# A change to a kernel

A Trainium2 kernel in raw Bass. Each change is traced through the code before it is run; then its result is given, and at the end why.

## The inputs

The reference program's inputs, by name, type and shape:

~~~text
L0_attn_x: float32 [16, 1024, 256]
L0_attn_W_omega: float32 [256, 256]
L0_attn_b_omega: float32 [256]
L0_attn_log_scale: float32 [256]
L0_attn_ln_gamma: float32 [1024]
L0_attn_ln_beta: float32 [1024]
L0_attn_W1: float32 [512, 1024]
L0_attn_b1: float32 [512]
L0_attn_W2: float32 [256, 512]
L0_attn_b2: float32 [256]
L0_ffn_W1: float32 [1024, 256]
L0_ffn_b1: float32 [1024]
L0_ffn_W2: float32 [256, 1024]
L0_ffn_b2: float32 [256]
~~~

## The kernel

This version passes the check below. Parts that the changes do not touch are left out, as marked.

~~~python
from contextlib import ExitStack
import concourse.bass as bass
from concourse import mybir
ALU = mybir.AluOpType
ACT = mybir.ActivationFunctionType
AX = mybir.AxisListType
F32 = mybir.dt.float32
F16 = mybir.dt.float16
BF16 = mybir.dt.bfloat16
U32 = mybir.dt.uint32
ABSMAX = bass.bass_isa.ReduceOp.absmax
P = 128
EPS = 1e-5
PI = 3.141592653589793
LN_SCALE = 512.0
SQUARE_SCALE = 1.0 / 64
RSTD_SCALE = 2.0 ** 14
# ... lines 18 to 20 left out
def phase_mixer_layer(nc, x, w_omega, b_omega, log_scale, ln_gamma, ln_beta, w1, b1, w2, b2,
                      f_w1, f_b1, f_w2, f_b2, pos_table, out):
    BATCH, SEQ, D = x.shape
    E1, C = w1.shape
    F = f_w1.shape[0]
    CH = 512
    NT = CH // P
    CHUNKS = BATCH * SEQ // CH
    KD, KC, KE, KF = D // P, C // P, E1 // P, F // P
    PER_SEQ = SEQ // CH
    assert PER_SEQ == 2 and KD == 2 and C == 4 * D and KE == 4 and KF == 8
    SLOTS = 4
    LAG = 3
    LOOP_FROM, LOOP_TO = 2, CHUNKS - 4
    x_v = x.rearrange("b (c t p) d -> (b c) p t d", t=NT, p=P)
    out_v = out.rearrange("b (c t p) d -> (b c) p t d", t=NT, p=P)
    ctx = ExitStack()
    with ctx:
        def sb(name, shape, dt=F32):
            return ctx.enter_context(nc.sbuf_tensor(name, shape, dt))
        def sem(name):
            return ctx.enter_context(nc.semaphore(name))
        ident = sb("ident", [P, P])
        ones = sb("ones", [P, P])
# ... lines 45 to 50 stand in the diff
        w1_lo = sb("w1_lo", [P, KC, E1], F16)
        w2_hi = sb("w2_hi", [P, KE, D], F16)
        w2_lo = sb("w2_lo", [P, KE, D], F16)
        fw1_t = sb("fw1_t", [P, KD, F], F16)
        fw2_t = sb("fw2_t", [P, KF, D], F16)
# ... lines 56 to 60 left out
        row_squares = sb("row_squares", [P, KE])
        one_half = sb("one_half", [P, 1])
        minus_mean = sb("minus_mean", [P, KE])
        b1_raw = sb("b1_raw", [P, KE])
        b1_dot = sb("b1_dot", [P, KE])
        b1_full = sb("b1_full", [P, KE])
        row_mean = sb("row_mean", [P, KE])
        fb1 = sb("fb1", [P, KF])
        relu_bias = sb("relu_bias", [P, KF])
# ... lines 70 to 72 left out
        h_up = sb("h_up", [P, 1])
        minus_half = sb("minus_half", [P, NT])
        mags = sb("mags", [P, 5])
        mags_all = sb("mags_all", [P, 5])
        pw = sb("pw", [P, 5])
        up = sb("up", [P, 5])
        down = sb("down", [P, 5])
        h_down = sb("h_down", [P, 1])
        z_down = sb("z_down", [P, 1])
        relu_scale = sb("relu_scale", [P, 1])
        abs_sums = sb("abs_sums", [P, 2])
        thr = sb("thr", [P, 2])
        neg_thr = sb("neg_thr", [P, 2])
        x_rows = sb("x_rows", [P, 2, NT, D])
        base = sb("base", [P, 2, NT, D])
        x1 = sb("x1", [P, 2, NT, D])
        xs = sb("xs", [P, NT, D])
        xs2 = sb("xs2", [P, NT, D])
# ... lines 91 to 123 left out
        rr = sb("rr", [P, KD, CH])
# ... lines 125 to 128 left out
        rb = sb("rb", [P, CH])
        q_hi = sqr[:, 1, 0:CH // 2].bitcast(F16)
        q_lo = sqr[:, 1, CH // 2:CH].bitcast(F16)
# ... lines 132 to 156 stand in the diff
        p_vec = sem("p_vec")
        p_om = sem("p_om")
        p_pos = sem("p_pos")
        p_tab = sem("p_tab")
        p_wo = sem("p_wo")
        p_w1 = sem("p_w1")
        p_w2 = sem("p_w2")
        p_fw1 = sem("p_fw1")
        p_fw2 = sem("p_fw2")
        p_zero = sem("p_zero")
        p_ident = sem("p_ident")
# ... lines 168 to 170 left out
        p_abs = sem("p_abs")
        p_mean = sem("p_mean")
        p_dot = sem("p_dot")
        p_squares = sem("p_squares")
        p_gamma = sem("p_gamma")
        p_rows = sem("p_rows")
# ... lines 177 to 183 stand in the diff
        p_hi = sem("p_hi")
        p_lo = sem("p_lo")
        p_plain = sem("p_plain")
        x_loaded = [sem(f"x_loaded{i}") for i in range(2)]
# ... lines 188 to 197 left out
        cmr_done, cmi_done = sem("cmr_done"), sem("cmi_done")
# ... lines 199 to 202 left out
        rr_done, ri_done = sem("rr_done"), sem("ri_done")
# ... lines 204 to 255 left out
        def need(eng, s, c, back=0):
            wait(eng, s, c.counts.value(1, c.more + 1 - back))
        def need_dma(eng, pair, c, back=0):
            wait(eng, pair[c.b], c.counts.value(8, 8 * (c.more - c.b - back) + 16))
        def need_block(eng, sems, m, c, back=0):
            wait(eng, sems[m % SLOTS], c.counts.value(2, 2 * (c.more - back) + m // SLOTS + 1))
        def stand_alone(eng):
            eng.wait_ge(p_ones, 1)
        def run(eng, step, first):
# ... lines 265 to 269 left out
                step(Step(counts, 1))
            for s in range(LOOP_TO, CHUNKS):
# ... lines 272 to 305 stand in the diff
            sp.dma_start(wo_in, w_omega.rearrange("(m p) d -> p m d", p=P)).then_inc(p_wo, 16)
            sp.dma_start(x_rows[:, 0], x_v[0]).then_inc(x_loaded[0], 16)
# ... lines 308 to 320 stand in the diff
                    sp.dma_start(x_rows[:, c.b], x_v[c.index]).then_inc(x_loaded[c.b], 16)
                if c := s.chunk(0):
                    need(sp, out_done, c)
                    sp.dma_start(out_v[c.index], x1[:, c.b]).then_inc(stored[c.b], 16)
            run(sp, step, -2)
            for i in range(2):
                sp.wait_ge(stored[i], 16 * (CHUNKS // 2))
        @block.gpsimd
        def _(pool):
            pool.memset(ident[:, :], 0.0).then_inc(p_zero, 1)
            pool.wait_ge(p_zero, 1)
            pool.affine_select(out=ident[:, :], in_=ident[:, :], compare_op=ALU.not_equal, fill=1.0, base=0,
                               pattern=[[-1, P]], channel_multiplier=1).then_inc(p_ident, 1)
# ... lines 334 to 360 left out
            def square_sums(c):
# ... lines 362 to 364 left out
                pool.tensor_tensor(sqr[:, :, :], sqr[:, :, :], turn[:, :, :], ALU.add).then_inc(q2_done, 1)
                need(pool, q2_done, c)
                pool.tensor_tensor(sqr[:, 0], sqr[:, 0], sqr[:, 1], ALU.add).then_inc(q_done, 1)
            def square_lo(c, after):
# ... lines 369 to 372 left out
                pool.tensor_tensor(q_lo, sqr[:, 0], q_hi, ALU.subtract).then_inc(ql_done, 1)
            def product_imag_sin(c):
                need(pool, mi_done, c)
                need(pool, sin_done, c)
                need(pool, rr_done, c, 1)
                pool.tensor_tensor(qa[:, :, :], mi[:, :, :], sn[:, :, :], ALU.mult).then_inc(qa_done, 1)
# ... lines 379 to 396 stand in the diff
            run(pool, step, -1)
        @block.scalar
        def _(act):
            for vector, src in ((b_om, b_omega), (lscale, log_scale)):
# ... lines 401 to 408 stand in the diff
                need(act, x1_done, c, 2)
                for j in range(NT):
                    last = act.activation(base[:, c.b, j], x_rows[:, c.b, j], ACT.Identity,
                                          scale=gain1[:, c.b, j:j + 1], bias=shift1[:, c.b, j:j + 1])
                last.then_inc(scaled_done, 1)
            def normalise_1(c):
                need(act, t1_done, c, 1)
                need(act, lean1_done, c)
                for j in range(NT):
                    last = act.activation(xs[:, j], x_rows[:, c.b, j], ACT.Identity,
                                          scale=rs1[:, c.b, j:j + 1], bias=lean1[:, c.b, j:j + 1])
# ... lines 420 to 440 left out
            def context_hi(c, part, ready, src):
                need(act, ready, c)
                need(act, w1_done[KE - 1], c, 2)
                act.copy(ch[:, c.b, 2 * part:2 * part + 2], src).then_inc(ch_done[part], 1)
            def square_real(c):
                need(act, mr_done, c)
                need(act, stats_done, c, 1)
                act.activation(sqr[:, :, :], mr[:, :, :], ACT.Square, scale=SQUARE_SCALE).then_inc(sqr_done, 1)
# ... lines 449 to 470 left out
            def first_out(c):
                need(act, t1_done, c)
                need(act, cmr_done, c, 1)
                need(act, cmi_done, c, 1)
                act.copy(xf[:, :, :], ps[:, 2:4]).then_inc(xf_done, 1)
                need(act, xf_done, c)
                act.copy(xh[:, :, :], xf[:, :, :]).then_inc(xh_done, 1)
            def relu(c, m):
# ... lines 479 to 483 left out
                act.activation(rf[:, m % SLOTS], ps[:, 4 + m % KE], ACT.Relu, scale=relu_scale[:, 0:1],
                               bias=relu_bias[:, m:m + 1]).then_inc(relu_done[m % SLOTS], 1)
            def relu_hi(c, m):
# ... lines 487 to 491 left out
                act.copy(rh[:, m % SLOTS], rf[:, m % SLOTS]).then_inc(rh_done[m % SLOTS], 1)
            def step(s):
                now, nxt, ahead, far = s.chunk(0), s.chunk(1), s.chunk(2), s.chunk(3)
                if ahead:
                    act.activation(idle_sine[:, :], half_pi[:, 0:1], ACT.Sin)
                    whole_turns(ahead)
                if now:
# ... lines 499 to 504 stand in the diff
                if now:
                    second_hi(now)
                if far:
# ... lines 508 to 511 left out
                    gelu(nxt, 1)
                if nxt:
# ... lines 514 to 519 stand in the diff
                        if m:
                            relu_hi(now, m - 1)
                    if m == 3 and nxt and now:
# ... lines 523 to 535 left out
            def group_hi(n):
                tiles, hi, lo, scale = groups[n]
                act.wait_ge(p_turned, n + 1)
                if lo is None:
                    act.copy(hi, ps[:, group_banks[n], :]).then_inc(p_plain, 1)
# ... lines 541 to 552 stand in the diff
                    act.wait_ge(p_abs, i)
# ... lines 554 to 593 stand in the diff
        @block.tensor
        def _(pe):
            pe.wait_ge(p_ident, 1)
# ... lines 597 to 651 left out
            def second_transposes(c):
                need(pe, xs2_done, c)
                need(pe, out_done, c, 1)
                for k in range(KD):
                    for j in range(NT):
                        last = pe.transpose(ps[:, k, j * P:(j + 1) * P], xs2[:, j, k * P:(k + 1) * P], ident[:, :])
                last.then_inc(t2_done, 1)
            def ffn_in(c, m, after):
# ... lines 660 to 665 stand in the diff
                    need(pe, z_done[m], after)
                passes = [(a, k) for k in range(KD) for a in (h2, l2)]
                for i, (a, k) in enumerate(passes):
                    last = pe.matmul(ps[:, 4 + m % KE], fw1_t[:, k, m * P:(m + 1) * P], a[:, k],
                                     start=(i == 0), stop=(i == len(passes) - 1))
                last.then_inc(f1_done[m % SLOTS], 1)
            def ffn_out(c, m):
                if m == 0:
                    need(pe, l2_done, c)
                    for j in range(NT):
                        pe.matmul(ps_rows_a[:, j], ones_h[:, :], bias_row[:, 1], start=(j % 2 == 0), stop=False,
                                  skip_group_check=True)
                need_block(pe, rh_done, m, c)
                need_block(pe, rl_done, m, c)
                for j in range(NT):
                    for a in (rh, rl):
                        last = pe.matmul(ps_rows_a[:, j], a[:, m % SLOTS, j * P:(j + 1) * P], fw2_t[:, m],
                                         start=False, stop=(m == KF - 1 and a is rl),
                                         skip_group_check=True)
                last.then_inc(f2_done[m % SLOTS], 1)
            def mixer_out(c, before):
# ... lines 687 to 692 stand in the diff
                for j in range(NT):
                    pe.matmul(ps_rows_b[:, j], ones_h[:, :], bias_row[:, 0], start=True, stop=False)
# ... lines 695 to 698 left out
                last.then_inc(w2_done, 1)
            def step(s):
# ... lines 701 to 708 stand in the diff
                    hidden(nxt, 2)
                    spread(nxt)
                    hidden(nxt, 3)
                for m in range(KF):
                    if now:
                        ffn_in(now, m, nxt)
                        if m >= LAG:
# ... lines 716 to 721 stand in the diff
                    omega(far)
# ... lines 723 to 728 stand in the diff
                    pe.wait_ge(p_mags, 1)
                elif scale == 1:
                    pe.wait_ge(p_fold, KE)
# ... lines 732 to 761 stand in the diff
        def _(dve):
            done = [0]
            def link(ins):
                done[0] += 1
                ins.then_inc(p_dve, 1)
                dve.wait_ge(p_dve, done[0])
            dve.memset(ones_h[:, :], 1.0)
            dve.memset(ones[:, :], 1.0).then_inc(p_ones, 1)
# ... lines 770 to 807 left out
            def first_lo(c):
                need(dve, xh_done, c)
                need(dve, omega_done, c, 1)
                dve.tensor_tensor(xl[:, :, :], xf[:, :, :], xh[:, :, :], ALU.subtract).then_inc(xl_done, 1)
# ... lines 812 to 864 left out
            def memory_imag(c):
                need(dve, sumi_done, c)
                need(dve, icarry_done, c)
                table = pos_inv[:, c.b * CH:(c.b + 1) * CH].unsqueeze(1).to_broadcast([P, KD, CH])
                dve.tensor_tensor(mi[:, :, :], mi[:, :, :], table, ALU.mult).then_inc(mi_done, 1)
# ... lines 870 to 955 left out
            def output(c):
                need_block(dve, f2_done, KF - 1, c)
                need(dve, xs2_done, c)
                dve.scalar_tensor_tensor(out=x1[:, c.b], in0=ps_rows_a, scalar=down[:, 4:5], in1=x1[:, c.b],
                                         op0=ALU.mult, op1=ALU.add).then_inc(out_done, 1)
            def step(s):
                before, now, nxt, ahead, far = s.chunk(-1), s.chunk(0), s.chunk(1), s.chunk(2), s.chunk(3)
# ... lines 963 to 966 left out
                if before:
                    output(before)
                if ahead:
# ... lines 970 to 975 stand in the diff
                    sums_imag(ahead)
                if nxt:
# ... lines 978 to 994 left out
                if ahead:
                    retrieve_real_cos(ahead)
# ... lines 997 to 1002 stand in the diff
                    if now:
                        relu_lo(now, m)
                    if m == 0 and nxt and now:
# ... lines 1006 to 1017 left out
                    if m == 5 and far:
                        first_lo(far)
                    if m == 5 and ahead:
                        context_lo(ahead, 1, cmi[:, :, :])
# ... lines 1022 to 1027 stand in the diff
                    phase_turns(far)
                if nxt:
                    statistics_2(nxt)
                    spread_2(nxt)
            def powers(cols):
                link(dve.tensor_scalar(pw[:, cols], pw[:, cols], 1e-30, None, ALU.max))
                link(dve.tensor_scalar(pw[:, cols].bitcast(U32), pw[:, cols].bitcast(U32), EXPONENT_BITS, None,
                                       ALU.bitwise_and))
# ... lines 1036 to 1058 stand in the diff
            for m in range(KD):
                link(dve.tensor_scalar(wo_in[:, m], wo_in[:, m], exp_ls[:, m:m + 1], 1.0 / (2 * PI),
# ... lines 1061 to 1132 stand in the diff
            context_lo(first, 0, cmr[:, :, :])
# ... lines 1134 to 1143 stand in the diff
            prepared(dve)
            run(dve, step, -1)
            output(Chunk(Counts(dve, CHUNKS - 2), 1))
# ... lines 1147 to 1149 left out
def kernel(**inputs):
# ... lines 1151 to 1155 left out
    for name in _INS:
        a = np.ascontiguousarray(inputs[name])
        arrays[f"in_{name}"] = a
        args.append(nc.dram_tensor(f"in_{name}", a.shape, mybir.dt.from_np(a.dtype), kind="ExternalInput").ap())
# ... lines 1160 to 1163 left out
    args.append(nc.dram_tensor("in_positions", table.shape, F32, kind="ExternalInput").ap())
    args.append(nc.dram_tensor("out_0", shape, F32, kind="ExternalOutput").ap())
# ... lines 1166 to 1168 left out
~~~

## The check

Each version is built for the chip and then run in the instruction-level simulator with its race detector on. The run must end, and the outputs must be finite and agree with the reference within bounds. A version can fail by a data race, a semaphore race, a deadlock, NaN or inf, wrong values, a read of memory that it has not written, or a refusal by the build. The simulator fills memory that was never written with NaN and refuses most reads of bytes that still belong to an earlier tile.

## Change 1, to the kernel above

~~~diff
--- before.py
+++ after.py
@@ -45,6 +45,11 @@
         pos_rsqrt = sb("pos_rsqrt", [P, SEQ])
         pos_inv = sb("pos_inv", [P, SEQ])
         bias_row = sb("bias_row", [P, 2, D], BF16)
+        ident_h = sb("ident_h", [P, P], F16)
+        minus_ident_h = sb("minus_ident_h", [P, P], F16)
+        minus_down = sb("minus_down", [P, 2, P], BF16)
+        bias_cols_in = sb("bias_cols_in", [P, 2, KD])
+        bias_piece = sb("bias_piece", [P, 2, KD], BF16)
         wo_hi = sb("wo_hi", [P, KD, D], F16)
         wo_lo = sb("wo_lo", [P, KD, D], F16)
         w1_hi = sb("w1_hi", [P, KC, E1], F16)
@@ -132,25 +137,29 @@
         ones_h = sb("ones_h", [P, P], F16)
         h2 = sb("h2", [P, KD, CH], F16)
         l2 = sb("l2", [P, KD, CH], F16)
-        rh = sb("rh", [P, SLOTS, CH], F16)
-        rl = sb("rl", [P, SLOTS, CH], F16)
         KB = 256
-        arena = sb("arena", [P, 56 * KB])
+        arena = sb("arena", [P, 64 * KB])
         ch = arena[:, 0:16 * KB].bitcast(F16).rearrange("p (b k n) -> p b k n", b=2, k=KC)
         cl = arena[:, 16 * KB:32 * KB].bitcast(F16).rearrange("p (b k n) -> p b k n", b=2, k=KC)
         z = arena[:, 32 * KB:40 * KB].rearrange("p (k n) -> p k n", k=KE)
         gh = arena[:, 40 * KB:44 * KB].bitcast(F16).rearrange("p (k n) -> p k n", k=KE)
         gl = arena[:, 44 * KB:48 * KB].bitcast(F16).rearrange("p (k n) -> p k n", k=KE)
         rf = arena[:, 48 * KB:56 * KB].rearrange("p (k n) -> p k n", k=SLOTS)
+        rh = arena[:, 56 * KB:60 * KB].bitcast(F16).rearrange("p (k n) -> p k n", k=SLOTS)
+        rl = arena[:, 60 * KB:64 * KB].bitcast(F16).rearrange("p (k n) -> p k n", k=SLOTS)
         w1_in = arena[:, 32 * KB:48 * KB].rearrange("p (m c) -> p m c", m=KE)
+        w1_gamma = arena[:, 0:16 * KB].rearrange("p (m c) -> p m c", m=KE)
         gamma_rows = arena[:, 16 * KB:20 * KB]
         beta_rows = arena[:, 20 * KB:24 * KB]
-        w_tmp = arena[:, 24 * KB:32 * KB]
-        fw1_in = arena[:, 0:8 * KB].rearrange("p (m d) -> p m d", m=KF)
-        fw2_in = arena[:, 8 * KB:16 * KB].rearrange("p (m f) -> p m f", m=KD)
-        w2_in = arena[:, 48 * KB:52 * KB].rearrange("p (m f) -> p m f", m=KD)
-        bias_in = arena[:, 54 * KB:56 * KB].rearrange("p (i d) -> p i d", i=2)
-        wo_in = arena[:, 52 * KB:54 * KB].rearrange("p (m d) -> p m d", m=KD)
+        w_tmp = arena[:, 24 * KB:28 * KB]
+        fw2_in = arena[:, 48 * KB:56 * KB].rearrange("p (m f) -> p m f", m=KD)
+        fw1_in = arena[:, 56 * KB:64 * KB].rearrange("p (m d) -> p m d", m=KF)
+        fw1_signs = x1[:, :, :, :].rearrange("p b t d -> p (b t d)").bitcast(F16)\
+            .rearrange("p (s m d) -> p s m d", s=2, m=KF)
+        fw2_signs = arena[:, 56 * KB:64 * KB].bitcast(F16).rearrange("p (s m f) -> p s m f", s=2, m=KD)
+        w2_in = xs2[:, :, :].rearrange("p t d -> p (t d)").rearrange("p (m f) -> p m f", m=KD)
+        wo_in = h2[:, :, :].rearrange("p k n -> p (k n)").bitcast(F32).rearrange("p (m d) -> p m d", m=KD)
+        bias_cols = l2[:, :, :].rearrange("p k n -> p (k n)").bitcast(F32).rearrange("p (i q) -> p i q", q=P)
         ps = ctx.enter_context(nc.psum_tensor("ps", [P, 8, CH], F32))
         ps_rows_a = ps[:, 0:2, :].rearrange("p b (t d) -> p (b t) d", d=D)
         ps_rows_b = ps[:, 4:6, :].rearrange("p b (t d) -> p (b t) d", d=D)
@@ -177,7 +186,14 @@
         p_dve = sem("p_dve")
         p_fold = sem("p_fold")
         p_mags = sem("p_mags")
+        p_spread = sem("p_spread")
+        p_root = sem("p_root")
         p_max = sem("p_max")
+        p_diag = sem("p_diag")
+        p_less = sem("p_less")
+        p_wo_lo = sem("p_wo_lo")
+        p_cols = sem("p_cols")
+        p_thr = sem("p_thr")
         p_scales = sem("p_scales")
         p_tern = sem("p_tern")
         p_turned = sem("p_turned")
@@ -272,34 +288,42 @@
                 step(Step(Counts(eng, s - s % 2), s % 2))
         groups = [([(wo_in, e, k) for k in range(KD) for e in range(KD)],
                    wo_hi[:, :, :].rearrange("p k e -> p (k e)"), wo_lo[:, :, :].rearrange("p k e -> p (k e)"), 0)]
-        for k in range(0, KF, 2):
-            groups.append(([(fw2_in, m, k + i) for i in range(2) for m in range(KD)],
-                           fw2_t[:, k:k + 2, :].rearrange("p k e -> p (k e)"), None, None))
-        for k in range(KD):
-            for half in range(2):
-                groups.append(([(fw1_in, 4 * half + m, k) for m in range(4)],
-                               fw1_t[:, k, 512 * half:512 * half + 512], None, None))
+        for k in range(KC):
+            groups.append(([(w1_gamma, m, k) for m in range(KE)], w1_hi[:, k, :], w1_lo[:, k, :], 1))
         for k in range(0, KE, 2):
             groups.append(([(w2_in, e, k + i) for i in range(2) for e in range(KD)],
                            w2_hi[:, k:k + 2, :].rearrange("p k e -> p (k e)"),
                            w2_lo[:, k:k + 2, :].rearrange("p k e -> p (k e)"), 2))
-        for k in range(KC):
-            groups.append(([(w1_in, m, k) for m in range(KE)], w1_hi[:, k, :], w1_lo[:, k, :], 1))
-        scaled_upto = [sum(g[2] is not None for g in groups[:n + 1]) for n in range(len(groups))]
-        plain_upto = [sum(g[2] is None for g in groups[:n + 1]) for n in range(len(groups))]
-        group_banks = [(0, 1, 4, 5, 6, 7)[n % 6] for n in range(len(groups))]
+        W1_GROUPS = range(1, 1 + KC)
+        W2_GROUPS = range(1 + KC, 1 + KC + KE // 2)
+        BIAS_GROUP = 1 + KC + KE // 2
+        groups.append(([(bias_cols, i, 0) for i in range(2 * KD)],
+                       bias_row[:, :, :].rearrange("p i d -> p (i d)"), None, None))
+        for k in range(KD):
+            for half in range(2):
+                groups.append(([(fw1_signs, 4 * half + m, k) for m in range(4)],
+                               fw1_t[:, k, 512 * half:512 * half + 512], None, None))
+        for k in range(0, KF, 2):
+            groups.append(([(fw2_signs, m, k + i) for i in range(2) for m in range(KD)],
+                           fw2_t[:, k:k + 2, :].rearrange("p k e -> p (k e)"), None, None))
+        SIGN_GROUPS = range(BIAS_GROUP + 1, len(groups))
+        FW1_TURNED = BIAS_GROUP + 1 + 2 * KD
+        group_banks = [0] + [(1, 4, 5, 6, 0)[n % 5] for n in range(KC + KE // 2)] + [1]
+        group_banks += [n % 2 for n in range(len(SIGN_GROUPS))]
         def group_out(eng, n):
-            if groups[n][2] is not None:
-                eng.wait_ge(p_lo, scaled_upto[n])
+            if n == 0:
+                eng.wait_ge(p_wo_lo, 1)
+            elif n < BIAS_GROUP:
+                eng.wait_ge(p_lo, n)
             else:
-                eng.wait_ge(p_plain, plain_upto[n])
+                eng.wait_ge(p_plain, n - BIAS_GROUP + 1)
         def first_chunks(eng):
             return [Chunk(Counts(eng, 0), more) for more in range(2)]
         def prepared(eng):
-            eng.wait_ge(p_lo, scaled_upto[-1])
-            eng.wait_ge(p_plain, plain_upto[-1])
-            eng.wait_ge(p_scales, 2)
-            eng.wait_ge(p_tab, 48)
+            eng.wait_ge(p_lo, len(W1_GROUPS))
+            eng.wait_ge(p_scales, 3)
+            eng.wait_ge(p_thr, 1)
+            eng.wait_ge(p_tab, 16)
         block = ctx.enter_context(nc.Block())
         @block.sync
         def _(sp):
@@ -308,13 +332,14 @@
             for vector, src in ((b1_raw, b1), (fb1, f_b1)):
                 sp.dma_start(vector[:, :], src.rearrange("(m p) -> p m", p=P),
                              allow_slow_non_contiguous=True).then_inc(p_vec, 16)
+            sp.dma_start(pos_rsqrt[:, :], pos_table[0].partition_broadcast(P)).then_inc(p_pos, 16)
+            for i, src in enumerate((b2, f_b2)):
+                sp.dma_start(bias_cols_in[:, i], src.rearrange("(m p) -> p m", p=P),
+                             allow_slow_non_contiguous=True).then_inc(p_vec, 16)
+            sp.dma_start(x_rows[:, 1], x_v[1]).then_inc(x_loaded[1], 16)
             sp.dma_start(fw1_in, f_w1.rearrange("(m p) d -> p m d", p=P)).then_inc(p_fw1, 16)
             sp.dma_start(fw2_in, f_w2.rearrange("(m p) f -> p m f", p=P)).then_inc(p_fw2, 16)
-            sp.dma_start(pos_rsqrt[:, :], pos_table[0].partition_broadcast(P)).then_inc(p_pos, 16)
-            sp.dma_start(x_rows[:, 1], x_v[1]).then_inc(x_loaded[1], 16)
             sp.dma_start(pos_inv[:, :], pos_table[1].partition_broadcast(P)).then_inc(p_tab, 16)
-            sp.dma_start(bias_in[:, 0], b2.partition_broadcast(P)).then_inc(p_tab, 16)
-            sp.dma_start(bias_in[:, 1], f_b2.partition_broadcast(P)).then_inc(p_tab, 16)
             def step(s):
                 if c := s.chunk(4):
                     need(sp, scaled_done, c, 2)
@@ -379,18 +404,10 @@
             first, second = first_chunks(pool)
             pool.wait_ge(p_om, 32)
             pool.tensor_tensor(exp_ls[:, :], e_base[:, :], lscale[:, :], ALU.pow).then_inc(p_exp, 1)
-            pool.wait_ge(p_mags, 1)
-            pool.partition_all_reduce(mags_all[:, 0:1], mags[:, 0:1], P, ABSMAX).then_inc(p_max, 1)
             inverse_std_1(first)
-            for m in range(KE):
-                pool.wait_ge(p_dot, m + 1)
-                pool.tensor_tensor(w1_in[:, m], w1_in[:, m], gamma_rows, ALU.mult).then_inc(p_gamma, 1)
+            pool.wait_ge(p_root, 1)
+            pool.tensor_tensor(mags_all[:, 1:2], mags_all[:, 1:2], one_half[:, :], ALU.pow).then_inc(p_max, 1)
             inverse_std_1(second)
-            pool.wait_ge(p_mags, 5)
-            pool.partition_all_reduce(mags_all[:, 1:5], mags[:, 1:5], P, ABSMAX).then_inc(p_max, 1)
-            pool.wait_ge(p_max, 2)
-            pool.tensor_tensor(mags_all[:, 1:2], mags_all[:, 1:2], one_half[:, :], ALU.pow).then_inc(p_max, 1)
-            pool.wait_ge(p_tab, 48)
             product_imag_sin(first)
             square_sums(first)
             prepared(pool)
@@ -401,8 +418,8 @@
                 act.dma_start(vector[:, :], src.rearrange("(m p) -> p m", p=P),
                               allow_slow_non_contiguous=True).then_inc(p_om, 16)
             act.dma_start(gamma_rows, ln_gamma.partition_broadcast(P)).then_inc(p_w1, 16)
+            act.dma_start(w1_in, w1.rearrange("(m p) c -> p m c", p=P)).then_inc(p_w1, 16)
             act.dma_start(beta_rows, ln_beta.partition_broadcast(P)).then_inc(p_w1, 16)
-            act.dma_start(w1_in, w1.rearrange("(m p) c -> p m c", p=P)).then_inc(p_w1, 16)
             act.dma_start(w2_in, w2.rearrange("(m p) f -> p m f", p=P)).then_inc(p_w2, 16)
             def base_scaled(c):
                 need(act, gain_done, c)
@@ -499,6 +516,13 @@
                     normalise_2(now)
                 if ahead:
                     sin_cos(ahead)
+                if nxt and not now:
+                    for n in W2_GROUPS:
+                        group_hi(n)
+                    for n in W2_GROUPS:
+                        group_lo(n)
+                    group_hi(BIAS_GROUP)
+                if ahead:
                     base_scaled(ahead)
                     context_hi(ahead, 0, cmr_done, cmr[:, :, :])
                     context_hi(ahead, 1, cmi_done, cmi[:, :, :])
@@ -514,6 +538,8 @@
                     gelu(nxt, 2)
                 if nxt and not now:
                     gelu(nxt, 3)
+                    for n in SIGN_GROUPS:
+                        group_hi(n)
                 for m in range(KF):
                     if now:
                         relu(now, m)
@@ -541,12 +567,33 @@
                 else:
                     act.activation(hi, ps[:, group_banks[n], :], ACT.Copy,
                                    scale=up[:, scale:scale + 1]).then_inc(p_hi, 1)
+            def group_lo(n):
+                tiles, hi, lo, scale = groups[n]
+                act.wait_ge(p_less, n)
+                act.activation(lo, ps[:, group_banks[n], :], ACT.Copy,
+                               scale=up[:, scale:scale + 1]).then_inc(p_lo, 1)
+            def row_square(m):
+                act.wait_ge(p_gamma, m + 1)
+                if m >= 2:
+                    act.wait_ge(p_squares, m - 1)
+                act.activation(dump[:, (m % 2) * C:(m % 2 + 1) * C], w1_gamma[:, m], ACT.Square,
+                               accum_out=row_squares[:, m:m + 1]).then_inc(p_squares, 1)
             first, second = first_chunks(act)
+            dump = base[:, :, :, :].rearrange("p b t d -> p (b t d)")
             normalise_1(first)
             act.wait_ge(p_scales, 1)
             group_hi(0)
+            row_square(0)
+            row_square(1)
             first_out(first)
-            dump = base[:, :, :, :].rearrange("p b t d -> p (b t d)")
+            row_square(2)
+            row_square(3)
+            act.activation(minus_mean[:, :], row_mean[:, :], ACT.Copy, scale=-1.0 / C).then_inc(p_rows, 1)
+            act.wait_ge(p_rows, 1)
+            act.wait_ge(p_squares, KE)
+            for m in range(KE):
+                act.activation(w1_gamma[:, m], w1_gamma[:, m], ACT.Identity,
+                               bias=minus_mean[:, m:m + 1]).then_inc(p_fold, 1)
             for i, (s, w) in enumerate(((p_fw1, fw1_in), (p_fw2, fw2_in))):
                 act.wait_ge(s, 16)
                 if i:
@@ -554,40 +601,27 @@
                 act.activation(dump, w.rearrange("p m d -> p (m d)"), ACT.Abs,
                                accum_out=abs_sums[:, i:i + 1]).then_inc(p_abs, 1)
             act.wait_ge(p_abs, 2)
-            for m in range(KE):
-                act.wait_ge(p_gamma, m + 1)
-                if m >= 2:
-                    act.wait_ge(p_rows, m - 1)
-                act.activation(dump[:, (m % 2) * C:(m % 2 + 1) * C], w1_in[:, m], ACT.Copy,
-                               accum_out=row_mean[:, m:m + 1]).then_inc(p_rows, 1)
-            act.wait_ge(p_rows, KE)
-            act.activation(minus_mean[:, :], row_mean[:, :], ACT.Copy, scale=-1.0 / C).then_inc(p_rows, 1)
             whole_turns(first)
+            act.wait_ge(p_scales, 2)
+            group_hi(1)
             sin_cos(first)
             normalise_1(second)
-            act.wait_ge(p_rows, KE + 1)
-            for m in range(KE):
-                if m >= 2:
-                    act.wait_ge(p_squares, m - 1)
-                act.activation(dump[:, (m % 2) * C:(m % 2 + 1) * C], w1_in[:, m], ACT.Square,
-                               accum_out=row_squares[:, m:m + 1]).then_inc(p_squares, 1)
-            act.wait_ge(p_squares, KE)
-            for m in range(KE):
-                act.activation(w1_in[:, m], w1_in[:, m], ACT.Identity,
-                               bias=minus_mean[:, m:m + 1]).then_inc(p_fold, 1)
-            base_scaled(first)
-            for n in range(1, 1 + plain_upto[-1]):
+            for n in range(2, 6):
                 group_hi(n)
-            square_real(first)
+            for n in range(1, 6):
+                group_lo(n)
             context_hi(first, 0, cmr_done, cmr[:, :, :])
             context_hi(first, 1, cmi_done, cmi[:, :, :])
+            first_out(second)
+            for n in range(6, 1 + KC):
+                group_hi(n)
+            for n in range(6, 1 + KC):
+                group_lo(n)
+            context_hi(first, 2, rr_done, rr[:, :, :])
+            square_real(first)
             square_imag(first)
-            first_out(second)
-            act.wait_ge(p_scales, 2)
-            for n in range(1 + plain_upto[-1], len(groups)):
-                group_hi(n)
-            context_hi(first, 2, rr_done, rr[:, :, :])
             context_hi(first, 3, ri_done, ri[:, :, :])
+            base_scaled(first)
             sums_hi(first)
             prepared(act)
             run(act, step, -1)
@@ -660,6 +694,8 @@
                 if m == 0:
                     need(pe, h2_done, c)
                     need(pe, l2_done, c)
+                    if isinstance(c.index, int) and c.index == 0:
+                        pe.wait_ge(p_plain, 1 + len(SIGN_GROUPS))
                 if m >= KE:
                     need_block(pe, relu_done, m - KE, c)
                 elif after:
@@ -687,6 +723,9 @@
                 if before:
                     need_block(pe, relu_done, KE, before)
                     need_block(pe, relu_done, KE + 1, before)
+                if not before:
+                    pe.wait_ge(p_lo, W2_GROUPS[-1])
+                    pe.wait_ge(p_plain, 1)
                 for m in range(KE):
                     need(pe, gh_done[m], c)
                     need(pe, gl_done[m], c)
@@ -701,8 +740,15 @@
                 now, nxt, ahead, far = s.chunk(0), s.chunk(1), s.chunk(2), s.chunk(3)
                 if nxt:
                     hidden(nxt, 0)
+                    if not now:
+                        for n in W2_GROUPS:
+                            turn_group(n)
                     hidden(nxt, 1)
                     context_stats(nxt, ahead)
+                    if not now:
+                        for n in W2_GROUPS:
+                            less_hi(n)
+                        turn_group(BIAS_GROUP)
                 if now:
                     second_transposes(now)
                 if nxt:
@@ -716,6 +762,9 @@
                             ffn_out(now, m - LAG)
                     if m == 1 and far:
                         first_transposes(far)
+                if nxt and not now:
+                    for n in SIGN_GROUPS:
+                        turn_signs(n)
                 if nxt:
                     mixer_out(nxt, now)
                 if far:
@@ -723,6 +772,10 @@
                 if now:
                     for m in range(KF - LAG, KF):
                         ffn_out(now, m)
+            def bank_free(n):
+                used = [i for i in range(n) if group_banks[i] == group_banks[n]]
+                if used:
+                    group_out(pe, used[-1])
             def turn_group(n):
                 tiles, hi, lo, scale = groups[n]
                 if scale == 0:
@@ -732,30 +785,56 @@
                 elif scale == 2:
                     pe.wait_ge(p_w2, 16)
                 else:
-                    pe.wait_ge(p_tern, 2)
-                if n >= 6:
-                    group_out(pe, n - 6)
+                    pe.wait_ge(p_cols, 1)
+                bank_free(n)
                 for q, (src, m, k) in enumerate(tiles):
                     last = pe.transpose(ps[:, group_banks[n], q * P:(q + 1) * P], src[:, m, k * P:(k + 1) * P],
                                         ident[:, :])
                 last.then_inc(p_turned, 1)
+            def turn_signs(n):
+                tiles = groups[n][0]
+                pe.wait_ge(p_tern, 2 if n < FW1_TURNED else 4)
+                bank_free(n)
+                for q, (src, m, k) in enumerate(tiles):
+                    to = ps[:, group_banks[n], q * P:(q + 1) * P]
+                    pe.matmul(to, src[:, 0, m, k * P:(k + 1) * P], ident_h[:, :], start=True, stop=False)
+                    last = pe.matmul(to, src[:, 1, m, k * P:(k + 1) * P], minus_ident_h[:, :], start=False, stop=True)
+                last.then_inc(p_turned, 1)
+            def less_hi(n):
+                tiles, hi, lo, scale = groups[n]
+                pe.wait_ge(p_hi, n + 1)
+                pe.matmul(ps[:, group_banks[n], :], minus_down[:, scale - 1], hi, start=False, stop=True,
+                          skip_group_check=True).then_inc(p_less, 1)
+            def spread_mags(first, last):
+                pe.wait_ge(p_mags, last)
+                for i in range(first, last):
+                    done = pe.transpose(ps[:, 7, (i - first) * P:(i - first + 1) * P],
+                                        mags[:, i:i + 1].to_broadcast([P, P]), ident[:, :])
+                done.then_inc(p_spread, 1)
             first, second = first_chunks(pe)
             turn_group(0)
+            spread_mags(0, 1)
             first_transposes(first)
-            pe.wait_ge(p_lo, 1)
+            pe.wait_ge(p_wo_lo, 1)
             omega(first)
-            pe.wait_ge(p_abs, 2)
-            pe.matmul(ps[:, 7, 0:2], ones[:, 0:P], abs_sums[:, :], start=True, stop=True).then_inc(p_mean, 1)
-            for n in range(1, 1 + plain_upto[-1]):
+            spread_mags(1, 2)
+            for n in range(1, 6):
                 turn_group(n)
+            pe.wait_ge(p_diag, 1)
+            less_hi(1)
             need(pe, u_done, first)
             first_transposes(second)
-            split_from = 1 + plain_upto[-1]
-            for n in range(split_from, split_from + 6):
+            for n in range(2, 6):
+                less_hi(n)
+            for n in range(6, 1 + KC):
                 turn_group(n)
+            pe.wait_ge(p_abs, 2)
+            pe.wait_ge(p_root, 1)
+            pe.matmul(ps[:, 7, 3 * P:3 * P + 2], ones[:, 0:P], abs_sums[:, :], start=True, stop=True).then_inc(p_mean, 1)
+            spread_mags(2, 5)
+            for n in range(6, 1 + KC):
+                less_hi(n)
             omega(second)
-            for n in range(split_from + 6, len(groups)):
-                turn_group(n)
             prepared(pe)
             run(pe, step, -1)
         @block.vector
@@ -970,6 +1049,11 @@
                     fraction(ahead)
                 if far:
                     statistics_1(far)
+                if nxt and not now:
+                    bias_pieces()
+                    dve.wait_ge(p_fw1, 16)
+                    signs(0, fw1_in, fw1_signs)
+                if far:
                     gains_1(far)
                 if ahead:
                     modulate(ahead)
@@ -997,6 +1081,9 @@
                     retrieve_imag_cos(ahead)
                     product_real_sin(ahead)
                 if nxt and not now:
+                    dve.wait_ge(p_fw2, 16)
+                    dve.wait_ge(p_tern, 2)
+                    signs(1, fw2_in, fw2_signs)
                     for m in range(KE):
                         gelu_lo(nxt, m)
                 for m in range(KF):
@@ -1022,6 +1109,8 @@
                 if ahead:
                     context_lo(ahead, 2, rr[:, :, :])
                     context_lo(ahead, 3, ri[:, :, :])
+                if nxt and not now:
+                    dve.wait_ge(p_turned, FW1_TURNED)
                 if nxt:
                     mixer_residual(nxt)
                 if far:
@@ -1036,23 +1125,24 @@
                 link(dve.reciprocal(up[:, cols], pw[:, cols]))
                 link(dve.tensor_scalar(up[:, cols], up[:, cols], 2.0 ** 14, None, ALU.mult))
                 return dve.tensor_scalar(down[:, cols], pw[:, cols], 2.0 ** -14, None, ALU.mult)
-            def bias_split(i, scale):
-                left, piece, row = bias_in[:, i], w_tmp[:, 0:D // 2].bitcast(BF16), w_tmp[:, D:2 * D]
-                link(dve.tensor_scalar(left, left, scale, None, ALU.mult))
+            def bias_pieces():
+                cols = bias_cols.rearrange("p (i m) q -> p i m q", i=2)
+                link(dve.memset(bias_cols, 0.0))
+                link(dve.tensor_scalar(bias_cols_in[:, 0], bias_cols_in[:, 0], h_up[:, 0:1], None, ALU.mult))
+                link(dve.tensor_scalar(bias_cols_in[:, 1], bias_cols_in[:, 1], up[:, 4:5], None, ALU.mult))
                 for n in range(3):
-                    link(dve.tensor_copy(piece, left))
-                    link(dve.tensor_tensor(left, left, piece, ALU.subtract))
-                    if n == 0:
-                        link(dve.tensor_scalar(row, piece, ident[:, 0:1], None, ALU.mult))
-                    else:
-                        link(dve.scalar_tensor_tensor(out=row, in0=piece, scalar=ident[:, n:n + 1], in1=row,
-                                                      op0=ALU.mult, op1=ALU.add))
-                link(dve.tensor_copy(bias_row[:, i], row))
-            def group_lo(n):
-                tiles, hi, lo, scale = groups[n]
-                dve.wait_ge(p_hi, scaled_upto[n])
-                dve.scalar_tensor_tensor(out=lo, in0=ps[:, group_banks[n], :], scalar=up[:, scale:scale + 1],
-                                         in1=hi, op0=ALU.mult, op1=ALU.subtract).then_inc(p_lo, 1)
+                    link(dve.tensor_copy(bias_piece[:, :, :], bias_cols_in[:, :, :]))
+                    last = dve.tensor_copy(cols[:, :, :, n], bias_piece[:, :, :])
+                    if n < 2:
+                        link(last)
+                        link(dve.tensor_tensor(bias_cols_in[:, :, :], bias_cols_in[:, :, :], bias_piece[:, :, :],
+                                               ALU.subtract))
+                last.then_inc(p_cols, 1)
+            def signs(i, w, into):
+                flat = w.rearrange("p m d -> p (m d)")
+                over, under = (into[:, s].rearrange("p m d -> p (m d)") for s in range(2))
+                dve.tensor_scalar(over, flat, thr[:, i:i + 1], None, ALU.is_gt).then_inc(p_tern, 1)
+                dve.tensor_scalar(under, flat, neg_thr[:, i:i + 1], None, ALU.is_lt).then_inc(p_tern, 1)
             first, second = first_chunks(dve)
             dve.wait_ge(p_wo, 16)
             dve.wait_ge(p_exp, 1)
@@ -1061,72 +1151,67 @@
                                        ALU.mult, ALU.mult))
             dve.tensor_reduce(mags[:, 0:1], wo_in, AX.XY, ALU.max, apply_absolute_value=True).then_inc(p_mags, 1)
             statistics_1(first)
-            dve.wait_ge(p_max, 1)
-            link(dve.tensor_copy(pw[:, 0:1], mags_all[:, 0:1]))
+            dve.wait_ge(p_spread, 1)
+            link(dve.tensor_reduce(pw[:, 0:1], ps[:, 7, 0:P], AX.X, ALU.max))
             powers(slice(0, 1)).then_inc(p_scales, 1)
             dve.wait_ge(p_scales, 1)
             gains_1(first)
             link(dve.tensor_tensor(om_bias[:, :], exp_ls[:, :], b_om[:, :], ALU.mult))
             link(dve.tensor_scalar(om_bias[:, :], om_bias[:, :], up[:, 0:1], LN_SCALE / (2 * PI), ALU.mult, ALU.mult))
-            group_lo(0)
+            dve.wait_ge(p_ident, 1)
+            dve.tensor_copy(ident_h[:, :], ident[:, :])
+            link(dve.tensor_scalar(minus_ident_h[:, :], ident[:, :], -1.0, None, ALU.mult))
+            dve.wait_ge(p_hi, 1)
+            dve.scalar_tensor_tensor(out=groups[0][2], in0=ps[:, group_banks[0], :], scalar=up[:, 0:1],
+                                     in1=groups[0][1], op0=ALU.mult, op1=ALU.subtract).then_inc(p_wo_lo, 1)
             unit_squares(first)
-            first_lo(first)
-            dve.wait_ge(p_vec, 32)
-            dve.tensor_reduce(mags[:, 4:5], fb1[:, :], AX.X, ALU.max,
-                              apply_absolute_value=True).then_inc(p_mags, 1)
+            def gamma_mult(m):
+                dve.tensor_tensor_reduce(w1_gamma[:, m], w1_in[:, m], gamma_rows, 1.0, 0.0, ALU.mult, ALU.add,
+                                         row_mean[:, m:m + 1]).then_inc(p_gamma, 1)
+            def beta_dot(m):
+                dve.tensor_tensor_reduce(w_tmp, w1_in[:, m], beta_rows, 1.0, 0.0, ALU.mult, ALU.add,
+                                         b1_dot[:, m:m + 1]).then_inc(p_dot, 1)
+                dve.wait_ge(p_dot, m + 1)
             dve.wait_ge(p_w1, 48)
             for m in range(KE):
-                dve.tensor_tensor_reduce(w_tmp[:, 0:C], w1_in[:, m], beta_rows, 1.0, 0.0, ALU.mult, ALU.add,
-                                         b1_dot[:, m:m + 1]).then_inc(p_dot, 1)
-                dve.wait_ge(p_dot, m + 1)
-            link(dve.tensor_tensor(b1_full[:, :], b1_dot[:, :], b1_raw[:, :], ALU.add))
-            dve.tensor_reduce(mags[:, 3:4], b1_full[:, :], AX.X, ALU.max,
-                              apply_absolute_value=True).then_inc(p_mags, 1)
-            dve.wait_ge(p_w2, 16)
-            dve.tensor_reduce(mags[:, 2:3], w2_in, AX.XY, ALU.max,
-                              apply_absolute_value=True).then_inc(p_mags, 1)
+                gamma_mult(m)
+            first_lo(first)
+            beta_dot(0)
+            beta_dot(1)
+            dve.wait_ge(p_squares, KE)
+            dve.tensor_reduce(mags[:, 1:2], row_squares[:, :], AX.X, ALU.max).then_inc(p_mags, 1)
+            beta_dot(2)
             dve.wait_ge(p_pos, 16)
             link(dve.tensor_scalar(pos_rsqrt[:, :], pos_rsqrt[:, :], down[:, 0:1], 1.0 / LN_SCALE, ALU.mult, ALU.mult))
             phase_turns(first)
+            dve.wait_ge(p_spread, 2)
+            dve.tensor_reduce(mags_all[:, 1:2], ps[:, 7, 0:P], AX.X, ALU.max).then_inc(p_root, 1)
             phase_sums(first)
+            dve.wait_ge(p_max, 1)
+            link(dve.tensor_copy(pw[:, 1:2], mags_all[:, 1:2]))
+            powers(slice(1, 2)).then_inc(p_scales, 1)
             fraction(first)
             statistics_1(second)
+            dve.wait_ge(p_scales, 2)
+            dve.tensor_scalar(minus_down[:, 0], ident[:, :], down[:, 1:2], -1.0, ALU.mult, ALU.mult).then_inc(p_diag, 1)
+            beta_dot(3)
+            dve.wait_ge(p_vec, 64)
+            link(dve.tensor_tensor(b1_full[:, :], b1_dot[:, :], b1_raw[:, :], ALU.add))
+            dve.wait_ge(p_w2, 16)
+            dve.tensor_reduce(mags[:, 2:3], w2_in, AX.XY, ALU.max, apply_absolute_value=True).then_inc(p_mags, 1)
+            dve.tensor_reduce(mags[:, 3:4], b1_full[:, :], AX.X, ALU.max,
+                              apply_absolute_value=True).then_inc(p_mags, 1)
+            dve.tensor_reduce(mags[:, 4:5], fb1[:, :], AX.X, ALU.max,
+                              apply_absolute_value=True).then_inc(p_mags, 1)
             gains_1(second)
             unit_squares(second)
-            dve.wait_ge(p_mean, 1)
-            link(dve.tensor_scalar(thr[:, :], ps[:, 7, 0:2], 1.0 / (F * D), EPS, ALU.mult, ALU.add))
-            link(dve.tensor_scalar(neg_thr[:, :], thr[:, :], -0.5, None, ALU.mult))
-            link(dve.tensor_scalar(thr[:, :], thr[:, :], 0.5, None, ALU.mult))
-            for i, w in enumerate((fw1_in, fw2_in)):
-                flat = w.rearrange("p m d -> p (m d)")
-                link(dve.tensor_scalar(w_tmp, flat, neg_thr[:, i:i + 1], None, ALU.is_lt))
-                dve.scalar_tensor_tensor(out=flat, in0=flat, scalar=thr[:, i:i + 1], in1=w_tmp, op0=ALU.is_gt,
-                                         op1=ALU.subtract).then_inc(p_tern, 1)
-                dve.wait_ge(p_tern, i + 1)
-            dve.wait_ge(p_squares, KE)
-            dve.tensor_reduce(mags[:, 1:2], row_squares[:, :], AX.X, ALU.max).then_inc(p_mags, 1)
             modulate(first)
             sums_imag(first)
             sums_real(first)
             carries(first)
-            dve.wait_ge(p_tab, 48)
+            dve.wait_ge(p_tab, 16)
+            memory_imag(first)
             memory_real(first)
-            memory_imag(first)
-            dve.wait_ge(p_max, 3)
-            link(dve.tensor_copy(pw[:, 1:3], mags_all[:, 1:3]))
-            link(dve.scalar_tensor_tensor(out=pw[:, 3:4], in0=mags_all[:, 1:2], scalar=C ** 0.5,
-                                          in1=mags_all[:, 3:4], op0=ALU.mult, op1=ALU.add))
-            link(dve.tensor_scalar(pw[:, 4:5], mags_all[:, 4:5], float(D), None, ALU.add))
-            link(powers(slice(1, 5)))
-            dve.tensor_tensor(h_down[:, :], down[:, 2:3], down[:, 3:4], ALU.mult)
-            dve.tensor_scalar(z_down[:, :], down[:, 1:2], 1.0 / RSTD_SCALE, None, ALU.mult)
-            link(dve.tensor_scalar(relu_scale[:, :], up[:, 4:5], 1.0 / LN_SCALE, None, ALU.mult))
-            link(dve.tensor_tensor(h_up[:, :], up[:, 2:3], up[:, 3:4], ALU.mult))
-            dve.wait_ge(p_tab, 48)
-            dve.wait_ge(p_ident, 1)
-            for i, scale in enumerate((h_up[:, 0:1], up[:, 4:5])):
-                bias_split(i, scale)
-            dve.tensor_scalar(relu_bias[:, :], fb1[:, :], up[:, 4:5], None, ALU.mult).then_inc(p_scales, 1)
             retrieve_real_cos(first)
             retrieve_imag_cos(first)
             product_real_sin(first)
@@ -1134,10 +1219,23 @@
             retrieve(first)
             retrieve_imag(first)
             first_lo(second)
+            dve.wait_ge(p_spread, 3)
+            link(dve.tensor_reduce(pw[:, 2:5], ps[:, 7, 0:3 * P].rearrange("p (i q) -> p i q", q=P), AX.X, ALU.max))
+            link(dve.scalar_tensor_tensor(out=pw[:, 3:4], in0=mags_all[:, 1:2], scalar=C ** 0.5,
+                                          in1=pw[:, 3:4], op0=ALU.mult, op1=ALU.add))
+            link(dve.tensor_scalar(pw[:, 4:5], pw[:, 4:5], float(D), None, ALU.add))
+            link(powers(slice(2, 5)))
+            dve.tensor_scalar(minus_down[:, 1], ident[:, :], down[:, 2:3], -1.0, ALU.mult, ALU.mult).then_inc(p_diag, 1)
+            dve.tensor_tensor(h_down[:, :], down[:, 2:3], down[:, 3:4], ALU.mult)
+            dve.tensor_scalar(z_down[:, :], down[:, 1:2], 1.0 / RSTD_SCALE, None, ALU.mult)
+            dve.tensor_scalar(relu_scale[:, :], up[:, 4:5], 1.0 / LN_SCALE, None, ALU.mult)
+            dve.tensor_scalar(relu_bias[:, :], fb1[:, :], up[:, 4:5], None, ALU.mult)
+            dve.tensor_tensor(h_up[:, :], up[:, 2:3], up[:, 3:4], ALU.mult).then_inc(p_scales, 1)
+            dve.wait_ge(p_mean, 1)
+            link(dve.tensor_scalar(thr[:, :], ps[:, 7, 3 * P:3 * P + 2], 1.0 / (F * D), EPS, ALU.mult, ALU.add))
+            link(dve.tensor_scalar(neg_thr[:, :], thr[:, :], -0.5, None, ALU.mult))
+            dve.tensor_scalar(thr[:, :], thr[:, :], 0.5, None, ALU.mult).then_inc(p_thr, 1)
             context_lo(first, 1, cmi[:, :, :])
-            for n in range(1, len(groups)):
-                if groups[n][2] is not None:
-                    group_lo(n)
             context_lo(first, 2, rr[:, :, :])
             context_lo(first, 3, ri[:, :, :])
             phase_turns(second)
~~~

### Trace

**Step 1, the hunks in order.**
- Buffers: five small SBUF tensors, about 1 KiB. `rh` and `rl` move into `arena` (56 to 64 KiB, neutral). `w1_gamma` is laid over `arena[0:16 KB]`, the bytes of `ch`. `fw1_in` and `fw2_in` move to 56..64 and 48..56 KB. `w2_in` lies over `xs2`, `wo_in` over `h2`, `bias_cols` over `l2`.
- Semaphores: `p_spread`, `p_root`, `p_diag`, `p_less`, `p_wo_lo`, `p_cols`, `p_thr`.
- Groups: 0 is wo, 1..8 are w1, 9..10 are w2, 11 is the bias, then sign groups. Banks are 0; 1,4,5,6,0,1,4,5,6,0; 1; then 0/1 alternating.
- Sync and Act queues: loads reordered.
- Pool: all-reduces and the gamma product removed.
- Act: `group_lo` and `row_square` added, preparation reordered.
- PE: `bank_free`, `turn_signs`, `less_hi`, `spread_mags`.
- DVE: `bias_pieces`, `signs`, `gamma_mult`, `beta_dot`, scales split in two.

**Step 2, counts of the w1 pipeline.** `group_hi(0)` makes `p_hi` 1 and group n makes it n+1. `less_hi(n)` waits `p_hi` n+1, and `group_lo(n)` waits `p_less` n and raises `p_lo` to n. For n = 1: 2, 1, 1. For n = 5: 6, 5, 5. For n = 8: 9, 8, 8. `turn_group(6)` reuses bank 1 of group 1, so it waits `p_lo` 1; group 7 (bank 4) waits 2 and group 8 (bank 5) waits 3. The numbers agree.

**Step 3, can the preparation lock up?** PE runs `turn_group(0)`, `spread_mags(0, 1)` on `p_mags` 1, transposes, `p_wo_lo`, `omega(first)`, `spread_mags(1, 2)` on `p_mags` 2. DVE raises `p_mags` to 2 after `p_squares` KE. Act's four `row_square` calls need only `p_gamma`, and `first_out(first)` between them needs only the first transposes, which come before PE's wait. DVE then meets `p_spread` 2, raises `p_root`, meets Pool's `p_max`, and raises `p_scales` to 2, which Act needs for `group_hi(1)`. No cycle is visible there.

**Step 4, bank 7.** `spread_mags(0, 1)` writes columns 0..127. DVE reduces them before its later `p_mags` 2, which PE awaits before writing again. The second spread is read under `p_root`, and PE waits `p_root` 1 before the mean matmul and the third spread. DVE's reads wait for `p_spread` 3 and `p_mean`. These accesses are ordered both ways.

**Step 5, who reads `w1_gamma` and for how long?** DVE writes it (`p_gamma`), Act squares and centres it (`p_fold`), and PE transposes group n from `src[:, m, k * P:(k + 1) * P]` with k = n-1 and all four m. One m row is C = 1024 floats, 4 KiB. So `w1_gamma[:, 0]` occupies bytes 0..4095 of `arena`: group 6 (k = 5) reads bytes 2560..3071 there, group 7 reads 3072..3583, group 8 reads 3584..4095.

**Step 6, who overwrites those bytes?** `ch` has b=2, k=8, n=512 in 2-byte elements, so one k is 1 KiB. `context_hi(first, 0)` writes `ch[:, 0, 0:2]`, bytes 0..2047: columns k = 0..3 of row m = 0, read by groups 1..4. Act has by then executed `group_hi(2)` to `group_hi(5)`, each behind `act.wait_ge(p_turned, n + 1)`. That write is ordered.

`context_hi(first, 1)` writes `ch[:, 0, 2:4]`, bytes 2048..4095: columns k = 4..7. Group 5 is covered by `p_turned` 6. Are groups 6, 7 and 8?

**Step 7, searching for an edge.** Act's program order is `group_lo(1..5)`, `context_hi(first, 0)`, `context_hi(first, 1)`, `first_out(second)`, and only then `group_hi(6..8)` with `p_turned` 7 to 9. Its last PE wait before the write is `p_less` 5. PE issues `less_hi(5)` and afterwards `turn_group(6)`, so `p_less` 5 says nothing about groups 6..8.

The write's own waits are `cmi_done` and `need(act, w1_done[KE - 1], c, 2)`, the latter with value 1+0-2 = -1, already met. `cmi_done` for the first chunk must come before DVE's `first_lo(second)`, since that needs `first_out(second)`, which Act runs after this write. The printed DVE waits ahead of it are `p_spread` 2, `p_max`, `p_scales` 2, `p_w2`, `p_vec`, `p_tab` and the like. PE's increments after group 8 are `p_mean`, `p_spread` 3, further `p_less` and `omega(second)`; the printed DVE code awaits the first two only after `first_lo(second)`.

The bodies that produce `cmi` are left out, but they work for the first chunk, and its omega precedes these groups. No printed edge leads from groups 6..8 to the write. The Trainium skill's overview says engines run in parallel and order only through semaphores, so PE's reads and Act's write of bytes 2560..4095 are unordered.

**Step 8, parts 2 and 3.** `context_hi(first, 2)` writes bytes 4096..6143 after `group_hi(8)`, hence after `p_turned` 9. Parts 2 and 3 are ordered; only part 1 is exposed.

**Step 9, what does `less_hi` add onto?** It uses `start=False` over 512 columns after four transposes into one bank. The Trainium skill's PSUM page says a `first_mm` write clears the bank's bits in the quadrants it writes, and an fp32 transpose sets only its own columns. If `pe.transpose` carries `first_mm`, only columns 384..511 stay set after the fourth, so columns 0..383 would be overwritten by minus hi. The low parts of w1 and w2 would then be wrong. The transpose's flag is not printed, so this remains a possible second fault, visible only in the output values.

**Step 10, remaining places.** `turn_signs` completes each tile's pair before the next `start=True`, so a cleared neighbour loses nothing. `signs(1, …)` overwrites `fw1_in` only after `p_tern` 2, and the same DVE did the reads; Act's Abs pass ends before `p_mean`. `mixer_residual` waits `p_turned` FW1_TURNED before touching `x1`. `row_square` alternates halves of `dump` (2048 floats, which is `base`), closed by `p_squares`. Group 0 tiles lie in `h2`, written much later.

**Step 11, weighing.** The first fault met is Act's copy into `ch[:, 0, 2:4]` against PE's transposes of groups 6 to 8 from `w1_gamma[:, 0]`. It is missing an order on every schedule and lies in the preparation, ahead of any output comparison. The accumulate-bit question of step 9 would show only at the end. The forecast is a data race.

Verdict before the run: it fails with a data race (chance of passing: 12 in 100).

### Result

The version failed with a data race.

~~~text
RaceCondition: Single-core race (core 0)
WRITE(arena) without proper synchronization with prior op READ(arena) which is PE instruction #60, but this WRITE is only synchronized with PE instructions through #59.
Prior Instruction I-1648 :  PE Matmult wait:S[p_lo]>=1 out=[dt.float32@ps_set+512:[[4096, 128], [1, 128]]] in=[dt.float32@ident_set:[[128, 128], [1, 128]], dt.float32@arena_set+640:[[16384, 128], [1, 128]]] start_tensor_calc=True stop_tensor_calc=True is_transpose=True tile_size=(128, 128) tile_position=(0, 0) 
Current Instruction I-475 : ACT TensorCopy wait:S[cmi_done]>=1 out=[dt.float16@arena_set+1024:[[32768, 128], [1, 1024]]] in=[dt.float32@cmi_set:[[1024, 128], [1, 1024]]]  update:S[ch_done1]++1
~~~

## Trying a fix

Step 7's race: PE's transpose reads arena+640 (group 6); Act writes ch from element 1024. The repair moves that write behind `group_hi(8)`, already awaiting `p_turned` 9. `start_tensor_calc=True` supports step 9: only the first tile may clear bits, hence identity matmuls in `turn_group`.

~~~diff
--- before.py
+++ after.py
@@ -612,5 +612,4 @@
                 group_lo(n)
             context_hi(first, 0, cmr_done, cmr[:, :, :])
-            context_hi(first, 1, cmi_done, cmi[:, :, :])
             first_out(second)
             for n in range(6, 1 + KC):
@@ -618,4 +617,5 @@
             for n in range(6, 1 + KC):
                 group_lo(n)
+            context_hi(first, 1, cmi_done, cmi[:, :, :])
             context_hi(first, 2, rr_done, rr[:, :, :])
             square_real(first)
@@ -789,6 +789,6 @@
                 bank_free(n)
                 for q, (src, m, k) in enumerate(tiles):
-                    last = pe.transpose(ps[:, group_banks[n], q * P:(q + 1) * P], src[:, m, k * P:(k + 1) * P],
-                                        ident[:, :])
+                    last = pe.matmul(ps[:, group_banks[n], q * P:(q + 1) * P], src[:, m, k * P:(k + 1) * P],
+                                     ident[:, :], start=(q == 0), stop=True, skip_group_check=True)
                 last.then_inc(p_turned, 1)
             def turn_signs(n):
~~~

Act now writes part 1 only after `p_turned` 9, so groups 6 to 8 have been read; PE needs no `ch_done` to get there, so no cycle appears. All four tiles keep their written bits for `less_hi`. The risks are the precision of the fp32 identity matmul and a race in left-out code, such as banks 4 to 6 in the first loop step. Passing is somewhat likelier than not. Chance of passing: 60 in 100.

The patched version failed with a data race.

~~~text
PsumBankConflict: PSUM bank conflict (core 0): Activation READ(ps) and the earlier PE WRITE(ps) both use PSUM bank 6, partitions 0-31, and nothing orders them: the earlier instruction is PE instruction #234 and engine Activation is only synchronized with PE instructions through #219. Two engines may not access one 2048-byte PSUM bank within the same 32-partition quadrant at the same time, reads included and whether or not their bytes overlap (here partitions 0-127 on PE and 0-127 on Activation): the bank is one single-ported RAM per partition and the hardware does not arbitrate. On trn2 the NEFF runs to completion and NRT reports TRAINIUM_NC_ERROR_TYPE_PSUM_COLLISION (NRT_EXEC_COMPLETED_WITH_ERR, code 1004), a colliding read can return corrupted data and a colliding Activation or DVE write is mostly dropped; measured for every pairing of a PE write, an Activation read or write and a DVE read or write in one block, clean across quadrants and across banks. Order the two with a semaphore wait, or put them on different banks. (neuron-cc's scheduler fences such pairs, in a pass concourse 
~~~

### A second try, on top of the first

The arena race is gone; another fault it hid now shows. The message, cut at its end, has Act reading bank 6 while PE #234's write of it is unordered; Act is synchronised only through PE #219. `group_banks` gives bank 6 to groups 3 and 9. #219 is likely `less_hi(9)`, which makes the reader `group_lo(9)`, waiting `p_less` 9. In the first step PE goes on to `less_hi(10)`, `turn_group(BIAS_GROUP)` and `hidden(nxt, 2)`, likely the writer in bank 6. The change added these W2 groups without a wait on `p_lo` before that call; the one in `mixer_out` comes too late. PE must wait `p_lo` 10 there, which covers bank 0 too. Later printed uses go through `bank_free`.

~~~diff
--- before.py
+++ after.py
@@ -750,4 +750,5 @@
                             less_hi(n)
                         turn_group(BIAS_GROUP)
+                        pe.wait_ge(p_lo, W2_GROUPS[-1])
                 if now:
                     second_transposes(now)
~~~

`p_lo` 10 comes from `group_lo(10)`, which follows `group_lo(9)` on Act and needs only `p_less` 10, raised by PE before the new wait. So both reads end before `hidden(nxt, 2)` and no cycle arises. What remains is that the bank of `hidden` is inferred, and that a further conflict or a wrong value in the sign groups may have been hidden behind this one. Passing is likelier than not. Chance of passing: 68 in 100.

The patched version passed the check.

In the passing run the check found no unordered pair; no run isolated the identity matmuls, and the patched version was not run on a chip. That PE #219 is `less_hi(9)` and that `hidden(nxt, 2)` writes bank 6 are guesses at left-out lines; the pass shows only that the new wait orders the pair. Corrections: "groups 3 and 9": bank 6 belongs to 4 and 9. "without a wait on `p_lo`": `prepared(pe)` does wait on it, but only to 8. "must wait `p_lo` 10": for bank 6 alone 9 is enough, since `group_lo(9)` is its last reader. "Later printed uses go through `bank_free`": `ffn_in` does not. Part 1's copy loses its earlier place and now also follows `group_lo(8)`, although a place after `group_hi(8)` would do.

## Why change 1 failed

**First race.** A working buffer laid over a preparation buffer may be written only after a wait that covers the last read of those bytes by another engine. The rule rests on the Trainium skill's overview: engines order only through semaphores. In the kernel before the change `w1_in` lay at 32 to 48 KB, clear of `ch`. A chip could be harmed too: float16 bytes could reach the transposes of w1 (not run).

**Second race.** PE may take a bank again only after the other engine's last read of it. The Trainium skill's PSUM page gives the rule: two engines may not be in one bank and quadrant at once. A wait on `p_hi` or `p_less` does not cover `group_lo`, which reads after `less_hi`; `p_lo` does. Before the change `prepared(pe)` awaited `p_lo` at `scaled_upto[-1]`, so the split of every group, w2 included, had ended before the first `hidden`. The change moved w2 past that point, and `prepared(pe)` now counts only the w1 groups.

The trace in hindsight. Step 7 decided the first race, with the bytes of steps 5 and 6. It rested partly on left-out bodies for the source of `cmi_done`; the message confirms that no order came through it.

The second race is missing from the trace: step 2 counted the w1 groups only, and step 4 followed bank 7 only, so the w2 groups in banks 6 and 0 went unchecked. Step 3 is also wrong that the four `row_square` calls need only `p_gamma`: the last two also wait on `p_squares`, which Act itself raises earlier, so no lock-up follows.

Step 9 left the transpose's flag open. The first message prints `start_tensor_calc=True` on one transpose, the tile with `q == 0`. The other three come from the same call, so they likely carry it too; by the PSUM page each of the four would then clear the bank's bits, and `less_hi` would overwrite columns 0 to 383. That was likely a real further fault, which no run showed by itself. The patched version does not have it, since only the tile with `q == 0` starts.

To carry over. When a change lays a preparation buffer over a working buffer, compute the bytes each early write covers and check that its wait passes the last read of exactly those bytes. When preparation moves into the first loop step, check that each bank it uses is released by its last reader before the loop writes it. When a later matmul accumulates onto several tiles of one bank, check which of them carries the start flag.
